# Reworked prologue of a two-layer LoRA/MoE kernel: paired small-weight transposes over four PSUM banks, adapter transposes interleaved with the x transposes, and reordered first steps of batch zero

A Trainium2 kernel in raw Bass, reviewed for correctness before it was run.

## The reference

~~~python
import numpy as np
import jax
import jax.numpy as jnp
def _softmax(x, axis=-1):
    return jax.nn.softmax(x, axis=axis)
def _gelu(x):
    return jax.nn.gelu(x, approximate=True)
def _silu(x):
    return jax.nn.silu(x)
def _sigmoid(x):
    return jax.nn.sigmoid(x)
def _layernorm(x, axis=-1, eps=1e-05):
    m = jnp.mean(x, axis=axis, keepdims=True)
    v = jnp.var(x, axis=axis, keepdims=True)
    return (x - m) / jnp.sqrt(v + eps)
def _scatter_add(tgt, idx, src, axis=0):
    return tgt.at[idx].add(src)
def _segment_sum(src, seg, n):
    return jax.ops.segment_sum(src, seg, n)
kernel_name = 'mk_cond_resid_d2_seqx_r2_091e92'
def setup_inputs(seed: int=0):
    np.random.seed(seed)
    _w = jnp.asarray
    def _rec_inputs():
        import jax
        import jax.numpy as jnp
        _rk = jax.random.key(seed)
        x = -7.109e-05 + 0.9999 * jax.random.normal(jax.random.fold_in(_rk, 1), (8, 512, 2048), jnp.float32)
        _lenS = 512 - jax.random.randint(jax.random.fold_in(_rk, 7), (8,), 0, max(1, 512 // 4) + 1, jnp.int32)
        _lenS2 = 512 - jax.random.randint(jax.random.fold_in(_rk, 8), (8,), 0, max(1, 512 // 4) + 1, jnp.int32)
        itok_B_4_50 = jax.random.randint(jax.random.fold_in(_rk, 11), (8,), 4, 51, jnp.int32)
        itok_B_0_7 = jax.random.randint(jax.random.fold_in(_rk, 12), (8,), 0, 8, jnp.int32)
        return (x, itok_B_4_50, itok_B_0_7)
    x, itok_B_4_50, itok_B_0_7 = _rec_inputs()
    def _L0_cond_setup():
        import jax, jax.numpy as jnp
        import numpy as np
        RANK = 16
        ALPHA = 16.0
        SCALING = ALPHA / RANK
        key = jax.random.key(seed)
        k1, k2, k3, k4 = jax.random.split(key, 4)
        batch, n_tok, d_in, d_out, n_adapters, rank = (8, 1024, 2048, 2048, 64, RANK)
        x = jax.random.normal(k1, (batch, n_tok, d_in), dtype=jnp.float32)
        A = jax.random.normal(k2, (n_adapters, d_out, rank), dtype=jnp.float32) * 0.02
        B = jax.random.normal(k3, (n_adapters, rank, d_in), dtype=jnp.float32)
        adapter_ids = jax.random.randint(k4, (batch,), 0, n_adapters, dtype=jnp.int32)
        return {'x': x, 'A': A, 'B': B, 'adapter_ids': adapter_ids}
    _L0_cond_all = _L0_cond_setup()
    _L0_cond_in = {k: v for k, v in _L0_cond_all.items() if k in ('A', 'B')}
    del _L0_cond_all
    def _L1_cond_setup():
        import jax, jax.numpy as jnp
        import numpy as np
        TOP_K = 2
        LANG_BIAS = 5.0
        SCALING = 32.0 / 16.0
        LANGUAGE_PAD_ID = -1
        key = jax.random.key(seed)
        ks = jax.random.split(key, 6)
        B, T, D, O, E, R = (4, 1024, 2048, 2048, 8, 16)
        x = jax.random.normal(ks[0], (B, T, D), dtype=jnp.float32)
        language_ids = jax.random.randint(ks[1], (B,), 0, E).astype(jnp.int64)
        W = jax.random.normal(ks[2], (O, D), dtype=jnp.float32) * (1.0 / np.sqrt(D))
        Wr = jax.random.normal(ks[3], (E, D), dtype=jnp.float32) * (1.0 / np.sqrt(D))
        A = jax.random.normal(ks[4], (E, R, D), dtype=jnp.float32) * (1.0 / np.sqrt(D))
        Bm = jax.random.normal(ks[5], (O, R), dtype=jnp.float32) * 0.0
        Bm = jnp.broadcast_to(Bm, (E, O, R)) + jax.random.normal(ks[5], (E, O, R), dtype=jnp.float32) * 0.02
        return {'x': x, 'language_ids': language_ids, 'W': W, 'Wr': Wr, 'A': A, 'B': Bm}
    _L1_cond_all = _L1_cond_setup()
    _L1_cond_in = {k: v for k, v in _L1_cond_all.items() if k in ('W', 'Wr', 'A', 'B')}
    del _L1_cond_all
    return {'x': x, 'itok_B_4_50': itok_B_4_50, 'itok_B_0_7': itok_B_0_7, 'L0_cond_A': _L0_cond_in['A'], 'L0_cond_B': _L0_cond_in['B'], 'L1_cond_W': _L1_cond_in['W'], 'L1_cond_Wr': _L1_cond_in['Wr'], 'L1_cond_A': _L1_cond_in['A'], 'L1_cond_B': _L1_cond_in['B']}
def reference(x, itok_B_4_50, itok_B_0_7, L0_cond_A, L0_cond_B, L1_cond_W, L1_cond_Wr, L1_cond_A, L1_cond_B):
    import jax
    import jax.numpy as jnp
    def _L0_cond_ref(x, A, B, adapter_ids):
        import jax, jax.numpy as jnp
        import numpy as np
        RANK = 16
        ALPHA = 16.0
        SCALING = ALPHA / RANK
        B_req = B[adapter_ids]
        A_req = A[adapter_ids]
        Bx = jnp.einsum('bni,bri->bnr', x, B_req)
        out = jnp.einsum('bnr,bor->bno', Bx, A_req)
        return out * SCALING
    def _L1_cond_ref(x, language_ids, W, Wr, A, B):
        import jax, jax.numpy as jnp
        import numpy as np
        TOP_K = 2
        LANG_BIAS = 5.0
        SCALING = 32.0 / 16.0
        LANGUAGE_PAD_ID = -1
        base = jnp.einsum('btd,od->bto', x, W)
        E = Wr.shape[0]
        logits = jnp.einsum('btd,ed->bte', x.astype(jnp.float32), Wr.astype(jnp.float32))
        expert_targets = language_ids
        valid = expert_targets >= 0
        tgt = jnp.where(valid, expert_targets, 0)
        bias = jax.nn.one_hot(tgt, E, dtype=logits.dtype) * LANG_BIAS
        bias = jnp.where(valid[:, None], bias, 0.0)
        logits = logits + bias[:, None, :]
        topw, topi = jax.lax.top_k(logits, TOP_K)
        weights = jax.nn.softmax(topw, axis=-1)
        gates = jnp.sum(jax.nn.one_hot(topi, E, dtype=weights.dtype) * weights[..., None], axis=-2)
        gates = gates.astype(x.dtype)
        h = jnp.einsum('btd,erd->bter', x, A)
        lora_out = jnp.einsum('bter,bte,eor->bto', h, gates, B)
        return base + SCALING * lora_out
    x = x + _L0_cond_ref(x, L0_cond_A, L0_cond_B, itok_B_4_50)
    x = x + _L1_cond_ref(x, itok_B_0_7, L1_cond_W, L1_cond_Wr, L1_cond_A, L1_cond_B)
    return x
_drawn_inputs = setup_inputs
def setup_inputs(seed=0):
    import zlib
    import numpy as np
    out = dict(_drawn_inputs(seed))
    spreads = {}
    factors = {}
    for name, (base, spread) in spreads.items():
        noise = np.random.default_rng([zlib.crc32(name.encode()), seed]).standard_normal(out[name].shape)
        drawn = base * np.exp(spread * noise) if base else spread * noise
        out[name] = jnp.asarray(drawn.astype(out[name].dtype))
    for name, factor in factors.items():
        out[name] = (out[name] * factor).astype(out[name].dtype)
    return out
~~~

## The kernel before

This version passed the check below.

~~~python
import concourse.bass as bass
from concourse import mybir
from contextlib import ExitStack
class Count:
    def __init__(self, sem, per, start=0, step=1):
        self.sem, self.per, self.start, self.step = sem, per, start, step
    def after(self, batch, n):
        return (batch * self.per + (self.start + n)) * self.step
def adapted_moe_lora_kernel(nc, x, adapter_ids, language_ids, A0, B0, W, Wr, A, Bm, out):
    f32, f32r, i32, u32 = mybir.dt.float32, mybir.dt.float32r, mybir.dt.int32, mybir.dt.uint32
    ALU = mybir.AluOpType
    ACT = mybir.ActivationFunctionType
    P = 128
    NB, T, D = x.shape
    NAD, _, R = A0.shape
    E = Wr.shape[0]
    LANG_BIAS, SCALING = 5.0, 2.0
    KT = D // P
    TT = T // P
    CW = 512
    NC = D // CW
    OJ = CW // P
    ER = E * R
    NAUX = ER + E
    AW = NAUX + R
    LOW = 256
    PPC = KT + 1
    PIECES = NC * PPC
    RING = 4
    AHEAD = RING - 1
    PAIRS = NC * KT // 2
    WBUF = 4
    XQ = 4
    NXQ = KT // XQ
    assert NB * R == P and ER == P and PIECES % RING == 0 and PAIRS % WBUF == 0 and TT == OJ == 4
    wt_scr = nc.dram_tensor("wt_scr", (NC, KT // 2, P, 2, CW), f32, kind="Internal").ap()
    g_scr = nc.dram_tensor("g_scr", (2, P, D + NAUX), f32, kind="Internal").ap()
    ctx = ExitStack()
    with ctx:
        def sem(name):
            return ctx.enter_context(nc.semaphore(name))
        def sb(name, shape, dt, c=ctx):
            return c.enter_context(nc.sbuf_tensor(name, shape, dt))
        ident = sb("ident", [P, P], f32)
        iota = sb("iota", [P, E], f32)
        bias = sb("bias", [P, NB, E], f32)
        awb = sb("awb", [P, KT, 2, AW], f32r)
        b0t = sb("b0t", [P, KT, P], f32)
        bt = sb("bt", [P, D], f32)
        xst = [sb(f"xst{i}", [P, TT, XQ * P], f32) for i in range(2)]
        w32 = [sb(f"w32_{i}", [P, 2, CW], f32) for i in range(WBUF)]
        wst = sb("wst", [P, RING, CW], f32)
        c_diag = sem("c_diag")
        d_x = [sem(f"d_x{i}") for i in range(2)]
        d_raw = [sem(f"d_raw{i}") for i in range(WBUF)]
        x_in = [Count(s, NXQ // 2, step=16) for s in d_x]
        x_v = x.rearrange("b (t p) n -> b p t n", p=P)
        raw_v = W.rearrange("(c j p) (m n) -> c m p j n", c=NC, p=P, n=2 * P)
        def raw_load(e, b, n):
            if n >= WBUF:
                e.wait_ge(c_wt, 2 * (n - WBUF) + 2)
            c, m = divmod(n, KT // 2)
            e.dma_start(raw(n), raw_v[c, m]).then_inc(d_raw[n % WBUF], 16)
        def add_identity(e, b, c, k):
            j, n = k - OJ * c, (c * KT + k) // 2
            if 0 <= j < OJ:
                e.wait_ge(d_raw[n % WBUF], 16 * (n // WBUF + 1))
                block = raw(n)[:, j, k % 2 * P:(k % 2 + 1) * P]
                e.tensor_tensor(out=block, in0=block, in1=ident[:, :], op=ALU.add).then_inc(c_diag, 1)
        def raw(n):
            return w32[n % WBUF][:, :, :].rearrange("p a n -> p (a n)").rearrange("p (j n) -> p j n", j=OJ)
        pa = ctx.enter_context(nc.psum_tensor("pa", [P, TT, CW], f32))
        GB, WB, XB = 1, 2, 3
        xh = sb("xh", [P, KT, T], f32r)
        xl = sb("xl", [P, KT, T], f32r)
        ost = sb("ost", [P, TT, CW], f32)
        a0h = sb("a0h", [P, KT, P], f32r)
        a0l = sb("a0l", [P, KT, P], f32r)
        g48 = sb("g48", [P, D + NAUX], f32r)
        st48 = sb("st48", [P, TT, P], f32)
        x_tp = Count(sem("s_tp"), KT)
        x_hi = Count(sem("s_xh"), KT)
        x_lo = Count(sem("s_xl"), KT)
        d_bn = sem("d_bn")
        bn = ost[:, :, :].rearrange("p t n -> p (t n)").rearrange("p (e j r) -> p e j r", e=E, j=KT)
        bnj = xst[1][:, :, :].rearrange("p t n -> p (t n)").rearrange("p (j n) -> p j n", j=KT)
        class Steps:
            def __init__(self):
                self.queues = {n: [] for n in ("pe", "act", "dve", "sp")}
            def add(self, engine, step, *args):
                self.queues[engine].append((step, args))
            def run(self, engine, e, b):
                for step, args in self.queues[engine]:
                    step(e, b, *args)
        G_ROWS = ((0, 0), (R, 0), (2 * R, 1))
        def first(b):
            return isinstance(b, int) and b == 0
        def x_bank(b, k):
            return WB if first(b) and k % 2 == 0 else XB
        def x_load(e, b, q):
            if q >= 2 or not first(b):
                e.wait_ge(x_tp.sem, x_tp.after(b, (q - 1) * XQ))
            e.dma_start(xst[q % 2][:, :, :],
                        x_v[bass.ds(b, 1), :, :, q * XQ * P:(q + 1) * XQ * P].rearrange("a p t n -> p (a t) n"))\
             .then_inc(x_in[q % 2].sem, 16)
        def x_transpose(e, b, k):
            q = k // XQ
            if k % XQ == 0:
                e.wait_ge(x_in[q % 2].sem, x_in[q % 2].after(b, q // 2 + 1))
            ahead = 2 if first(b) else 1
            if k >= ahead or not first(b):
                e.wait_ge(x_lo.sem, x_lo.after(b, k + 1 - ahead))
            for t in range(TT):
                last = e.transpose(pa[:, x_bank(b, k), t * P:(t + 1) * P], xst[q % 2][:, t, k % XQ * P:(k % XQ + 1) * P],
                                   ident[:, :])
            last.then_inc(x_tp.sem, 1)
        def x_split_hi(e, b, k):
            e.wait_ge(x_tp.sem, x_tp.after(b, k + 1))
            e.copy(xh[:, k, :], pa[:, x_bank(b, k), :]).then_inc(x_hi.sem, 1)
        def x_split_lo(e, b, k):
            e.wait_ge(x_hi.sem, x_hi.after(b, k + 1))
            e.tensor_tensor(out=xl[:, k, :], in0=pa[:, x_bank(b, k), :], in1=xh[:, k, :].bitcast(f32),
                            op=ALU.subtract).then_inc(x_lo.sem, 1)
        def x_block(s, k, shift):
            for engine, step in (("pe", x_transpose), ("act", x_split_hi), ("dve", x_split_lo)):
                s.add(engine, lambda e, b, k, step=step: step(e, b + shift, k), k)
        s1 = ExitStack()
        with s1:
            an = sb("an", [P, D], f32, s1)
            wrn = sb("wrn", [E, D], f32, s1)
            b0n = sb("b0n", [P, D], f32, s1)
            a0p = sb("a0p", [P, KT, NB, R], f32, s1)
            ids = sb("ids", [1, NB], i32, s1)
            lid = sb("lid", [P, NB], i32, s1)
            lidf = sb("lidf", [P, NB], f32, s1)
            ioi = sb("ioi", [P, E], i32, s1)
            xp = [s1.enter_context(nc.psum_tensor(f"xp{i}", [P, CW], f32)) for i in range(2)]
            ap = [s1.enter_context(nc.psum_tensor(f"ap{i}", [P, CW], f32)) for i in range(2)]
            wst_row = wst[:, :, :].rearrange("p a n -> p (a n)")
            a0n = wst_row.rearrange("p (b j r) -> p b j r", b=NB, j=KT)
            a0t = wst_row
            d_a0, c_a0p, c_at, c_ac, c_ah, c_al = (sem(n) for n in ("d_a0", "c_a0p", "c_at", "c_ac", "c_ah", "c_al"))
            d_ids, d_lid, d_a, d_b0 = (sem(n) for n in ("d_ids", "d_lid", "d_a", "d_b0"))
            c_pool, c_xp, c_xd, c_b0, c_lang = (sem(n) for n in ("c_pool", "c_xp", "c_xd", "c_b0", "c_lang"))
            def w_small_transpose(e, b, k):
                if k == 0:
                    e.wait_ge(d_a, 32)
                    e.wait_ge(d_b0, 16 * NB)
                if k >= 2:
                    e.wait_ge(c_xd, k - 1)
                cols = slice(k * P, (k + 1) * P)
                e.transpose(xp[k % 2][:, 0:ER], an[:, cols], ident[:, :])
                e.transpose(xp[k % 2][:, ER:NAUX], wrn[:, cols], ident[0:E, 0:E])
                e.transpose(xp[k % 2][:, NAUX:NAUX + P], b0n[:, cols], ident[:, :]).then_inc(c_xp, 1)
            def w_small_hi(e, b, k):
                e.wait_ge(c_xp, k + 1)
                e.copy(awb[:, k, 0, 0:NAUX], xp[k % 2][:, 0:NAUX])
                e.copy(b0t[:, k, :], xp[k % 2][:, NAUX:NAUX + P]).then_inc(c_b0, 1)
            def w_small_lo(e, b, k):
                e.wait_ge(c_b0, k + 1)
                e.tensor_tensor(out=awb[:, k, 1, 0:NAUX], in0=xp[k % 2][:, 0:NAUX],
                                in1=awb[:, k, 0, 0:NAUX].bitcast(f32), op=ALU.subtract).then_inc(c_xd, 1)
            def small_block(s, k):
                for engine, step in (("pe", w_small_transpose), ("act", w_small_hi), ("dve", w_small_lo)):
                    s.add(engine, step, k)
            def a0_order(e, b):
                e.wait_ge(d_a0, 16 * NB)
                e.tensor_copy(a0p[:, :, :, :], a0n.rearrange("p b j r -> p j b r")).then_inc(c_a0p, 1)
            def a0_transpose(e, b, g):
                if g == 0:
                    e.wait_ge(c_a0p, 1)
                if 2 <= g < 6:
                    e.wait_ge(c_ac, g - 1)
                if g == 4:
                    e.wait_ge(c_ac, 4)
                if g >= 6:
                    e.wait_ge(c_al, g - 5)
                for m in range(4):
                    at = 4 * (g % 4) + m
                    block = a0p[:, at, :, :].rearrange("p b r -> p (b r)") if g < 4 else a0t[:, at * P:(at + 1) * P]
                    last = e.transpose(ap[g % 2][:, m * P:(m + 1) * P], block, ident[:, :])
                last.then_inc(c_at, 1)
            def a0_copy(e, b, g):
                e.wait_ge(c_at, g + 1)
                e.copy(a0t.rearrange("c (p j) -> c j p", j=KT)[:, 4 * g:4 * g + 4, :],
                       ap[g % 2][:, :].rearrange("c (j p) -> c j p", j=4)).then_inc(c_ac, 1)
            def a0_hi(e, b, g):
                e.wait_ge(c_at, 4 + g + 1)
                e.copy(a0h[:, 4 * g:4 * g + 4, :].rearrange("p k n -> p (k n)"), ap[g % 2][:, :]).then_inc(c_ah, 1)
            def a0_lo(e, b, g):
                e.wait_ge(c_ah, g + 1)
                e.tensor_tensor(out=a0l[:, 4 * g:4 * g + 4, :].rearrange("p k n -> p (k n)"), in0=ap[g % 2][:, :],
                                in1=a0h[:, 4 * g:4 * g + 4, :].rearrange("p k n -> p (k n)").bitcast(f32),
                                op=ALU.subtract).then_inc(c_al, 1)
            start = Steps()
            for k in range(KT):
                if k >= KT // 2:
                    small_block(start, 2 * k - KT)
                    small_block(start, 2 * k - KT + 1)
                x_block(start, k, 0)
                if k % XQ == XQ - 1 and k // XQ + 2 < NXQ:
                    start.add("act", x_load, k // XQ + 2)
            start.add("dve", a0_order)
            for g in range(4):
                start.add("pe", a0_transpose, g)
                start.add("act", a0_copy, g)
            for g in range(4):
                start.add("pe", a0_transpose, 4 + g)
                start.add("act", a0_hi, g)
                start.add("dve", a0_lo, g)
            for k in range(OJ):
                start.add("dve", lambda e, b, k: add_identity(e, b, 0, k), k)
            with nc.Block() as block:
                @block.gpsimd
                def _(e):
                    e.memset(ident[:, :], 0.0).then_inc(c_pool, 1)
                    e.iota(ioi[:, :], pattern=[[1, E]], base=0, channel_multiplier=0).then_inc(c_pool, 1)
                    e.wait_ge(c_pool, 2)
                    e.affine_select(out=ident[:, :], in_=ident[:, :], compare_op=ALU.not_equal, fill=1.0, base=0,
                                    pattern=[[-1, P]], channel_multiplier=1).then_inc(c_pool, 1)
                    e.tensor_copy(iota[:, :], ioi[:, :]).then_inc(c_pool, 1)
                    e.memset(g48[:, :].bitcast(f32), 0.0)
                    e.memset(st48[:, :, :], 0.0)
                @block.sync
                def _(e):
                    e.dma_start(an[:, :], A.rearrange("e r d -> (e r) d")).then_inc(d_a, 16)
                    e.dma_start(wrn[:, :], Wr).then_inc(d_a, 16)
                    for q in range(2):
                        e.dma_start(xst[q][:, :, :], x_v[0, :, :, q * XQ * P:(q + 1) * XQ * P]).then_inc(d_x[q], 16)
                    for n in range(WBUF):
                        raw_load(e, 0, n)
                    e.dma_start(bn, Bm.rearrange("e (p j) r -> p e j r", p=P)).then_inc(d_bn, 16)
                @block.scalar
                def _(e):
                    e.dma_start(ids[:, :], adapter_ids.rearrange("(a n) -> a n", a=1)).then_inc(d_ids, 16)
                    e.dma_start(lid[:, :], language_ids.rearrange("(a n) -> a n", a=1).to_broadcast([P, NB]))\
                     .then_inc(d_lid, 16)
                    e.wait_ge(d_ids, 16)
                    adapter = [e.value_load(ids[0:1, b:b + 1], min_val=0, max_val=NAD - 1) for b in range(NB)]
                    for b, a in enumerate(adapter):
                        e.dma_start(b0n[b * R:(b + 1) * R, :], B0[bass.ds(a, 1), :, :].rearrange("a r d -> (a r) d"))\
                         .then_inc(d_b0, 16)
                    for b, a in enumerate(adapter):
                        e.dma_start(a0n[:, b, :, :], A0[bass.ds(a, 1), :, :].rearrange("a (p j) r -> p (a j) r", p=P))\
                         .then_inc(d_a0, 16)
                    start.run("act", e, 0)
                    e.wait_ge(c_b0, KT)
                    e.copy(awb[:, :, 0, NAUX:AW], b0t[:, :, 0:R]).then_inc(c_b0, 1)
                @block.vector
                def _(e):
                    e.wait_ge(c_pool, 4)
                    e.wait_ge(d_lid, 16)
                    e.tensor_copy(lidf[:, :], lid[:, :]).then_inc(c_lang, 1)
                    e.wait_ge(c_lang, 1)
                    e.tensor_tensor(out=bias[:, :, :], in0=iota[:, :].unsqueeze(1).to_broadcast([P, NB, E]),
                                    in1=lidf[:, :].unsqueeze(2).to_broadcast([P, NB, E]), op=ALU.is_equal)\
                     .then_inc(c_lang, 1)
                    e.wait_ge(c_lang, 2)
                    e.tensor_scalar(bias[:, :, :], bias[:, :, :], LANG_BIAS, None, ALU.mult).then_inc(c_lang, 1)
                    start.run("dve", e, 0)
                    e.wait_ge(c_b0, KT + 1)
                    e.tensor_tensor(out=awb[:, :, 1, NAUX:AW], in0=b0t[:, :, 0:R],
                                    in1=awb[:, :, 0, NAUX:AW].bitcast(f32), op=ALU.subtract).then_inc(c_xd, 1)
                @block.tensor
                def _(e):
                    e.wait_ge(c_pool, 3)
                    start.run("pe", e, 0)
        gs = sb("gs", [P, 2, CW], f32r)
        gx = sb("gx", [P, 2, NAUX], f32)
        wh = sb("wh", [P, RING, CW], f32r)
        wl = sb("wl", [P, RING, CW], f32r)
        bxt = sb("bxt", [P, T], f32r)
        aux = sb("aux", [P, TT, AW], f32)
        auxl = sb("auxl", [P, TT, AW], f32)
        lg = sb("lg", [P, TT, E], f32)
        mx = sb("mx", [P, TT, E], f32)
        ix = sb("ix", [P, TT, E], u32)
        ixf = sb("ixf", [P, TT, 2], f32)
        df = sb("df", [P, TT], f32)
        ex = sb("ex", [P, TT], f32)
        den = sb("den", [P, TT], f32)
        rec = sb("rec", [P, TT], f32)
        wt2 = sb("wt2", [P, TT, 2], f32)
        oh = sb("oh", [P, TT, 2, E], f32)
        ohw = sb("ohw", [P, TT, 2, E], f32)
        gate = sb("gate", [P, TT, E], f32)
        hg = auxl[:, :, 0:ER]
        hgh = sb("hgh", [P, T], f32r)
        hgl = sb("hgl", [P, T], f32r)
        acc = [ctx.enter_context(nc.psum_tensor(f"acc{t}", [P, CW], f32)) for t in range(TT)]
        c_wt, c_wc, c_gx, c_gm, c_gh, c_gl, d_gs, d_g48 = (
            sem(n) for n in ("c_wt", "c_wc", "c_gx", "c_gm", "c_gh", "c_gl", "d_gs", "d_g48"))
        c_bt, c_bnj = sem("c_bt"), sem("c_bnj")
        d_wst = [sem(f"d_wst{i}") for i in range(2)]
        s_w = [sem(f"s_w{i}") for i in range(WBUF)]
        s_o = [sem(f"s_o{t}") for t in range(TT)]
        s_g = sem("s_g")
        s_z = sem("s_z")
        w_in = [Count(s, PAIRS // WBUF, -(PAIRS // WBUF), step=16) for s in s_w]
        o_out = [Count(s, NC, 1, step=16) for s in s_o]
        g_in = Count(s_g, 3, -3, step=16)
        made_hi = Count(sem("s_wh"), PIECES)
        made_lo = Count(sem("s_wl"), PIECES)
        used = Count(sem("s_pe"), PIECES, AHEAD + 1)
        summed = Count(sem("s_acc"), NC * TT)
        ev_act = Count(sem("s_eva"), NC * TT // 2, 2)
        ev_dve = Count(sem("s_evd"), NC * TT // 2, 2)
        aux_pe = Count(sem("s_aux"), 4)
        aux_act = Count(sem("s_axa"), 6)
        aux_dve = Count(sem("s_axd"), 13 + 2 * TT)
        b0_act = Count(sem("s_b0a"), 1)
        b0_dve = Count(sem("s_b0d"), 1, 1)
        def chunk_tile(c, t):
            return TT // 2 * c + t // 2 + 1
        def w_load(e, b, n):
            c, kk = divmod(n % PAIRS, KT // 2)
            gone = n - WBUF
            if first(b):
                e.wait_ge(c_wt, 2 * gone + 2)
                e.wait_ge(d_wst[n % 2], 16 * (n % PAIRS // 2 + 1))
            else:
                pieces = gone // (KT // 2) * PPC + gone % (KT // 2) * 2 + 2
                e.wait_ge(made_lo.sem, made_lo.after(b, pieces))
            e.dma_start(w32[n % WBUF][:, :, :], wt_scr[c, kk]).then_inc(w_in[n % WBUF].sem, 16)
        def w_source(b, c, k):
            if k == KT:
                return bt[:, c * CW:(c + 1) * CW]
            return wst[:, k % RING, :] if first(b) else w32[k // 2 % WBUF][:, k % 2, :]
        def w_split_hi(e, b, c, k):
            i = c * PPC + k
            if k < KT and first(b):
                e.wait_ge(c_wc, c * KT + k + 1)
            elif k == KT and first(b):
                e.wait_ge(c_bt, KT // 2)
            elif k < KT and k % 2 == 0:
                n = c * KT // 2 + k // 2
                e.wait_ge(w_in[n % WBUF].sem, w_in[n % WBUF].after(b, n // WBUF + 1))
            e.wait_ge(used.sem, used.after(b, i + 1 - RING))
            e.copy(wh[:, i % RING, :], w_source(b, c, k)).then_inc(made_hi.sem, 1)
        def w_split_lo(e, b, c, k):
            i = c * PPC + k
            e.wait_ge(made_hi.sem, made_hi.after(b, i + 1))
            e.tensor_tensor(out=wl[:, i % RING, :], in0=w_source(b, c, k), in1=wh[:, i % RING, :].bitcast(f32),
                            op=ALU.subtract).then_inc(made_lo.sem, 1)
        def w_transpose(e, b, c, k):
            w, n = c * KT + k, (c * KT + k) // 2
            if k % 2 == 0:
                e.wait_ge(d_raw[n % WBUF], 16 * (n // WBUF + 1))
            if 0 <= k - OJ * c < OJ:
                e.wait_ge(c_diag, k + 1)
            if w == RING:
                e.wait_ge(aux_dve.sem, aux_dve.after(b, 1))
            if w:
                e.wait_ge(c_wc, w)
            else:
                e.wait_ge(x_lo.sem, x_lo.after(0, KT))
            for j in range(OJ):
                last = e.transpose(pa[:, WB, j * P:(j + 1) * P], raw(n)[:, j, k % 2 * P:(k % 2 + 1) * P], ident[:, :])
            last.then_inc(c_wt, 1)
        def w_copy(e, b, c, k):
            w = c * KT + k
            e.wait_ge(c_wt, w + 1)
            if w >= RING:
                e.wait_ge(d_wst[w // 2 % 2], 16 * (w // 4))
                e.wait_ge(made_lo.sem, (w - RING) // KT * PPC + (w - RING) % KT + 1)
            e.copy(wst[:, k % RING, :], pa[:, WB, :]).then_inc(c_wc, 1)
        def w_store(e, b, n):
            c, m = divmod(n, KT // 2)
            e.wait_ge(c_wc, 2 * n + 2)
            e.dma_start(wt_scr[c, m], wst[:, n % 2 * 2:n % 2 * 2 + 2, :]).then_inc(d_wst[n % 2], 16)
        def g_aux(e, b):
            for k in range(KT):
                for s, w in enumerate((a0h, a0l)):
                    last = e.matmul(pa[:, GB, 0:2 * AW], w[:, k, :], awb[:, k, :, :].rearrange("p s n -> p (s n)"),
                                    start=k + s == 0, stop=k == KT - 1 and s == 1)
            last.then_inc(c_gm, 1)
        def g_aux_lo(e, b):
            e.wait_ge(c_gm, 1)
            e.copy(gx[:, 1, :], pa[:, GB, AW:AW + NAUX]).then_inc(c_gx, 1)
        def g_aux_sum(e, b):
            e.wait_ge(c_gx, 1)
            e.tensor_tensor(out=gx[:, 0, :], in0=pa[:, GB, 0:NAUX], in1=gx[:, 1, :], op=ALU.add).then_inc(c_gx, 1)
        def g_products(e, b, c, k):
            i = c * PPC + k
            if k == 0:
                e.wait_ge(c_gl, c + 1)
            e.wait_ge(made_lo.sem, made_lo.after(b, i + 1))
            s = i % RING
            e.matmul(pa[:, GB, :], a0h[:, k, :], wh[:, s, :], start=k == 0, stop=False)
            e.matmul(pa[:, GB, :], a0h[:, k, :], wl[:, s, :], start=False, stop=False)
            last = e.matmul(pa[:, GB, :], a0l[:, k, :], wh[:, s, :], start=False, stop=k == KT - 1)
            if k == KT - 1:
                last.then_inc(c_gm, 1)
        def g_round(r):
            return (pa[:, GB, :], CW, (r - 1) * CW) if r else (gx[:, 0, :], NAUX, D)
        def g_hi(e, b, r):
            source, n, _ = g_round(r)
            e.wait_ge(c_gm, r + 1) if r else e.wait_ge(c_gx, 2)
            if r:
                e.wait_ge(d_gs, 32 * r)
                e.wait_ge(d_g48, 48 * r)
            e.copy(gs[:, 0, 0:n], source).then_inc(c_gh, 1)
        def g_lo(e, b, r):
            source, n, _ = g_round(r)
            e.wait_ge(c_gh, r + 1)
            e.tensor_tensor(out=gs[:, 1, 0:n], in0=source, in1=gs[:, 0, 0:n].bitcast(f32), op=ALU.subtract)\
             .then_inc(c_gl, 1)
        def g_out(e, b, r):
            _, n, at = g_round(r)
            e.wait_ge(c_gl, r + 1)
            for row, part in G_ROWS:
                e.dma_start(g48[row:row + R, at:at + n].bitcast(f32), gs[0:R, part, 0:n].bitcast(f32))\
                 .then_inc(d_g48, 16)
            for part in range(2):
                e.dma_start(g_scr[part, :, at:at + n], gs[:, part, 0:n].bitcast(f32)).then_inc(d_gs, 16)
        def bt_transpose(e, b, q):
            if q == 0:
                e.wait_ge(c_bnj, E)
                wait_aux(e, b, dve=4)
            else:
                e.wait_ge(c_bt, 2 * q)
            for j in range(4):
                last = e.transpose(pa[:, XB, j * P:(j + 1) * P], bnj[:, 4 * q + j, :], ident[:, :])
            last.then_inc(c_bt, 1)
        def bt_copy(e, b, q):
            e.wait_ge(c_bt, 2 * q + 1)
            e.copy(bt[:, :].rearrange("c (p j) -> c j p", j=KT)[:, 4 * q:4 * q + 4, :],
                   pa[:, XB, :].rearrange("c (j p) -> c j p", j=4)).then_inc(c_bt, 1)
        def scratch_done(e, b):
            e.wait_ge(d_gs, 32 * (NC + 1))
            for s in d_wst:
                e.wait_ge(s, 16 * PAIRS // 2)
        def three_products(e, o, h, l, s, start):
            e.matmul(o, h, wh[:, s, :], start=start, stop=False)
            e.matmul(o, h, wl[:, s, :], start=False, stop=False)
            return e.matmul(o, l, wh[:, s, :], start=False, stop=False)
        def products(e, b, c, k):
            i = c * PPC + k
            if first(b) and k == 0:
                g_products(e, b, c, 0)
            if first(b) and k + 1 < KT:
                g_products(e, b, c, k + 1)
            e.wait_ge(made_lo.sem, made_lo.after(b, i + 1))
            if k == KT and c == 0:
                e.wait_ge(aux_dve.sem, aux_dve.after(b, aux_dve.per))
            for t in range(TT):
                toks = slice(t * P, (t + 1) * P)
                if k == 0:
                    ev = (ev_dve, ev_act)[t % 2]
                    e.wait_ge(ev.sem, ev.after(b, chunk_tile(c - 1, t)))
                if k < KT:
                    last = three_products(e, acc[t][:, :], xh[:, k, toks], xl[:, k, toks], i % RING, k == 0)
                else:
                    last = three_products(e, acc[t][:, :], hgh[:, toks], hgl[:, toks], i % RING, False)
                if t == TT - 1:
                    last.then_inc(used.sem, 1)
                if k == KT:
                    if first(b) and t == 0:
                        e.wait_ge(d_g48, 48 * (c + 2))
                    e.matmul(acc[t][:, :], bxt[:, toks], g48[:, c * CW:(c + 1) * CW], start=False, stop=True)\
                     .then_inc(summed.sem, 1)
        def evacuate(e, b, c, t):
            e.wait_ge(summed.sem, summed.after(b, c * TT + t + 1))
            e.wait_ge(o_out[t].sem, o_out[t].after(b, c))
            if t % 2:
                e.copy(ost[:, t, :], acc[t][:, :]).then_inc(ev_act.sem, 1)
            else:
                e.tensor_copy(ost[:, t, :], acc[t][:, :]).then_inc(ev_dve.sem, 1)
        def store(e, b, c, t):
            ev = (ev_dve, ev_act)[t % 2]
            e.wait_ge(ev.sem, ev.after(b, chunk_tile(c, t)))
            e.dma_start(out[bass.ds(b, 1), t * P:(t + 1) * P, c * CW:(c + 1) * CW].rearrange("a p n -> p (a n)"),
                        ost[:, t, :]).then_inc(o_out[t].sem, 16)
        def g_load(e, b):
            e.wait_ge(summed.sem, summed.after(b, 0))
            for row, part in G_ROWS:
                e.dma_start(g48[row:row + R, :].bitcast(f32), g_scr[part, bass.ds(b * R, R), :]).then_inc(s_g, 16)
        def aux_sums(e, b):
            e.wait_ge(b0_dve.sem, b0_dve.after(b, 0))
            for t in range(TT):
                toks = slice(t * P, (t + 1) * P)
                if first(b) and t == GB:
                    e.wait_ge(c_gx, 2)
                if first(b) and t == WB:
                    e.wait_ge(c_wc, RING)
                for k in range(KT):
                    if t == 0:
                        e.wait_ge(x_lo.sem, x_lo.after(b, k + 1))
                    passes = [(xh, 2 * AW), (xl, LOW)]
                    for m, (w, n) in enumerate(passes if k < KT - 1 else passes[::-1]):
                        last = e.matmul(pa[:, t, 0:n], w[:, k, toks],
                                        awb[:, k, :, :].rearrange("p s n -> p (s n)")[:, 0:n],
                                        start=k + m == 0, stop=k == KT - 1 and m == 1)
            last.then_inc(aux_pe.sem, 1)
        def wait_aux(e, b, pe=0, act=0, dve=0):
            for count, n in ((aux_pe, pe), (aux_act, act), (aux_dve, dve)):
                if n:
                    e.wait_ge(count.sem, count.after(b, n))
        def act_1(e, b):
            wait_aux(e, b, pe=1)
            e.copy(auxl[:, :, :], pa[:, :, AW:2 * AW]).then_inc(aux_act.sem, 1)
        def dve_1(e, b):
            wait_aux(e, b, act=1)
            e.tensor_tensor(out=aux[:, :, :], in0=pa[:, :, 0:AW], in1=auxl[:, :, :], op=ALU.add)\
             .then_inc(aux_dve.sem, 1)
        def act_2(e, b):
            wait_aux(e, b, dve=1)
            e.copy(st48[:, :, 0:R].bitcast(f32r), aux[:, :, NAUX:AW]).then_inc(aux_act.sem, 1)
            e.copy(st48[:, :, 2 * R:3 * R].bitcast(f32r), aux[:, :, NAUX:AW]).then_inc(aux_act.sem, 1)
        def dve_2(e, b):
            wait_aux(e, b, act=2)
            e.tensor_tensor(out=st48[:, :, R:2 * R], in0=aux[:, :, NAUX:AW], in1=st48[:, :, 0:R], op=ALU.subtract)\
             .then_inc(aux_dve.sem, 1)
        def pe_2(e, b):
            wait_aux(e, b, act=3, dve=2)
            for t in range(TT):
                last = e.transpose(pa[:, 0, t * P:(t + 1) * P], st48[:, t, :], ident[:, :])
            last.then_inc(aux_pe.sem, 1)
        def act_3(e, b):
            wait_aux(e, b, pe=2)
            e.copy(bxt[:, :], pa[:, 0, :]).then_inc(aux_act.sem, 1)
        def pe_3(e, b):
            wait_aux(e, b, act=4)
            if first(b):
                e.wait_ge(d_g48, 48)
            else:
                e.wait_ge(s_g, g_in.after(b, 3))
            for t in range(TT):
                last = e.matmul(pa[:, t // 2 * XB, t % 2 * NAUX:(t % 2 + 1) * NAUX], bxt[:, t * P:(t + 1) * P], g48[:, D:D + NAUX], start=True, stop=True)
            last.then_inc(aux_pe.sem, 1)
        def dve_3(e, b):
            wait_aux(e, b, pe=3)
            for m in range(2):
                e.tensor_tensor(out=aux[:, 2 * m:2 * m + 2, 0:NAUX], in0=aux[:, 2 * m:2 * m + 2, 0:NAUX],
                                in1=pa[:, m * XB, 0:2 * NAUX].rearrange("p (t n) -> p t n", t=2), op=ALU.add)\
                 .then_inc(aux_dve.sem, 1)
            wait_aux(e, b, dve=4)
            e.tensor_tensor(out=lg[:, :, :], in0=aux[:, :, ER:NAUX],
                            in1=bias[:, bass.ds(b, 1), :].to_broadcast([P, TT, E]), op=ALU.add)\
             .then_inc(aux_dve.sem, 1)
            wait_aux(e, b, dve=5)
            e.sem_inc(s_z, 1)
            for t in range(TT):
                e.max(mx[:, t, :], lg[:, t, :]).then_inc(aux_dve.sem, 1)
            wait_aux(e, b, dve=5 + TT)
            e.tensor_tensor(out=df[:, :], in0=mx[:, :, 1], in1=mx[:, :, 0], op=ALU.subtract).then_inc(aux_dve.sem, 1)
            for t in range(TT):
                e.max_index(ix[:, t, :], mx[:, t, :], lg[:, t, :]).then_inc(aux_dve.sem, 1)
        N3 = 6 + 2 * TT
        def act_4(e, b):
            wait_aux(e, b, dve=6 + TT)
            e.activation(ex[:, :], df[:, :], ACT.Exp).then_inc(aux_act.sem, 1)
        def dve_4(e, b):
            wait_aux(e, b, dve=N3)
            e.tensor_copy(ixf[:, :, :], ix[:, :, 0:2]).then_inc(aux_dve.sem, 1)
            wait_aux(e, b, act=5)
            e.tensor_scalar(den[:, :], ex[:, :], 1.0 / SCALING, 1.0 / SCALING, ALU.mult, ALU.add)\
             .then_inc(aux_dve.sem, 1)
            wait_aux(e, b, dve=N3 + 1)
            e.tensor_tensor(out=oh[:, :, :, :],
                            in0=iota[:, :].unsqueeze(1).unsqueeze(1).to_broadcast([P, TT, 2, E]),
                            in1=ixf[:, :, :].unsqueeze(3).to_broadcast([P, TT, 2, E]), op=ALU.is_equal)\
             .then_inc(aux_dve.sem, 1)
            wait_aux(e, b, dve=N3 + 2)
            e.reciprocal(wt2[:, :, 0], den[:, :]).then_inc(aux_dve.sem, 1)
            wait_aux(e, b, dve=N3 + 4)
            e.tensor_tensor(out=wt2[:, :, 1], in0=wt2[:, :, 0], in1=ex[:, :], op=ALU.mult).then_inc(aux_dve.sem, 1)
            wait_aux(e, b, dve=N3 + 5)
            e.tensor_tensor(out=ohw[:, :, :, :], in0=oh[:, :, :, :],
                            in1=wt2[:, :, :].unsqueeze(3).to_broadcast([P, TT, 2, E]), op=ALU.mult)\
             .then_inc(aux_dve.sem, 1)
        def dve_5(e, b):
            wait_aux(e, b, dve=N3 + 6)
            e.tensor_tensor(out=gate[:, :, :], in0=ohw[:, :, 0, :], in1=ohw[:, :, 1, :], op=ALU.add)\
             .then_inc(aux_dve.sem, 1)
            wait_aux(e, b, dve=N3 + 7)
            for t in range(TT):
                last = e.tensor_tensor(out=hg[:, t, :].rearrange("p (e r) -> p e r", e=E),
                                       in0=aux[:, t, 0:ER].rearrange("p (e r) -> p e r", e=E),
                                       in1=gate[:, t, :].unsqueeze(2).to_broadcast([P, E, R]), op=ALU.mult)
                last.then_inc(aux_dve.sem, 1)
        N5 = N3 + 7 + TT
        def pe_4(e, b):
            wait_aux(e, b, dve=N5)
            for t in range(TT):
                last = e.transpose(pa[:, 0, t * P:(t + 1) * P], hg[:, t, :], ident[:, :])
            last.then_inc(aux_pe.sem, 1)
        def act_5(e, b):
            wait_aux(e, b, pe=4)
            e.copy(hgh[:, :], pa[:, 0, :]).then_inc(aux_act.sem, 1)
        def dve_6(e, b):
            wait_aux(e, b, act=6)
            e.tensor_tensor(out=hgl[:, :], in0=pa[:, 0, :], in1=hgh[:, :].bitcast(f32), op=ALU.subtract)\
             .then_inc(aux_dve.sem, 1)
        aux_dve.per = N5 + 1
        def next_b0_hi(e, b):
            wait_aux(e, b, pe=1)
            e.copy(awb[:, :, 0, NAUX:AW], b0t[:, :, bass.ds((b + 1) * R, R)]).then_inc(b0_act.sem, 1)
        def next_b0_lo(e, b):
            e.wait_ge(b0_act.sem, b0_act.after(b, 1))
            e.tensor_tensor(out=awb[:, :, 1, NAUX:AW], in0=b0t[:, :, bass.ds((b + 1) * R, R)],
                            in1=awb[:, :, 0, NAUX:AW].bitcast(f32), op=ALU.subtract).then_inc(b0_dve.sem, 1)
        AUX_AT = {1: (("pe", pe_2), ("act", act_3)),
                  3: (("pe", pe_3), ("dve", dve_3)),
                  5: (("act", act_4), ("dve", dve_4)),
                  7: (("dve", dve_5),),
                  9: (("pe", pe_4), ("act", act_5), ("dve", dve_6))}
        pieces = [(c, k) for c in range(NC) for k in range(PPC)]
        def make(s, i):
            if i < PIECES and pieces[i][1] < KT:
                c, k = pieces[i]
                s.add("pe", w_transpose, c, k)
                s.add("act", w_copy, c, k)
                if k % 2:
                    n = (c * KT + k) // 2
                    if n + WBUF < PAIRS:
                        s.add("sp", raw_load, n + WBUF)
                    s.add("sp", w_store, n)
        def split(s, i, zero, more):
            if i < PIECES:
                c, k = pieces[i]
                s.add("act", w_split_hi, c, k)
                s.add("dve", w_split_lo, c, k)
                n = (c * KT + k) // 2
                if k < KT and k % 2 and (n + WBUF >= PAIRS if zero else more or n + WBUF < PAIRS):
                    s.add("sp", w_load, n + WBUF)
        def batch(zero=False, more=True):
            s = Steps()
            if zero:
                for i in range(RING):
                    make(s, i)
                s.add("pe", g_aux)
                for engine, step in (("act", g_aux_lo), ("dve", g_aux_sum)):
                    s.add(engine, step)
                for engine, step in (("act", g_hi), ("dve", g_lo), ("sp", g_out)):
                    s.add(engine, step, 0)
            for i in range(AHEAD):
                split(s, i, zero, more)
            s.add("pe", aux_sums)
            for engine, step in (("act", act_1), ("dve", dve_1), ("act", act_2), ("dve", dve_2)):
                s.add(engine, step)
            for i, (c, k) in enumerate(pieces):
                if zero:
                    make(s, i + RING)
                    if i + RING + 2 < PIECES and pieces[i + RING + 2][1] < KT:
                        s.add("dve", add_identity, *pieces[i + RING + 2])
                split(s, i + AHEAD, zero, more)
                s.add("pe", products, c, k)
                if zero and c == 0 and 8 <= k < 8 + KT // 4:
                    s.add("pe", bt_transpose, k - 8)
                    s.add("act", bt_copy, k - 8)
                if zero and k == KT - 2:
                    for engine, step in (("act", g_hi), ("dve", g_lo), ("sp", g_out)):
                        s.add(engine, step, c + 1)
                if c == 0:
                    for engine, step in AUX_AT.get(k, ()):
                        s.add(engine, step)
                if more and c == 1 and k == 0:
                    s.add("act", next_b0_hi)
                    s.add("dve", next_b0_lo)
                    for q in range(2):
                        s.add("act", lambda e, b, q: x_load(e, b + 1, q), q)
                if more and c == NC - 1 and k < KT:
                    x_block(s, k, 1)
                    if k % XQ == XQ - 1 and k // XQ + 2 < NXQ:
                        s.add("act", lambda e, b, q: x_load(e, b + 1, q), k // XQ + 2)
                if k == KT:
                    for t in range(TT):
                        s.add(("dve", "act")[t % 2], evacuate, c, t)
                    for t in range(TT):
                        s.add("sp", store, c, t)
            if zero:
                s.add("sp", scratch_done)
            if more:
                s.add("sp", lambda e, b: g_load(e, b + 1))
            return s
        zeroth, body, final = batch(zero=True), batch(), batch(more=False)
        def run(engine, e):
            zeroth.run(engine, e, 0)
            with e.Fori(1, NB - 1) as b:
                body.run(engine, e, b)
            final.run(engine, e, NB - 1)
        def begin(e, *counts):
            for count in counts:
                e.sem_inc(count.sem, count.start * count.step)
        with nc.Block() as block:
            @block.gpsimd
            def _(e):
                e.wait_ge(d_bn, 16)
                for m in range(E):
                    e.tensor_copy(bnj[:, :, m * R:(m + 1) * R], bn[:, m, :, :]).then_inc(c_bnj, 1)
            @block.sync
            def _(e):
                begin(e, *o_out)
                run("sp", e)
                for t in range(TT):
                    e.wait_ge(o_out[t].sem, o_out[t].after(NB, 0))
            @block.scalar
            def _(e):
                begin(e, ev_act)
                run("act", e)
            @block.vector
            def _(e):
                begin(e, ev_dve, b0_dve)
                run("dve", e)
            @block.tensor
            def _(e):
                begin(e, used)
                run("pe", e)
_INS = ["x", "itok_B_4_50", "itok_B_0_7", "L0_cond_A", "L0_cond_B", "L1_cond_W", "L1_cond_Wr", "L1_cond_A", "L1_cond_B"]
_OUTS = [((8, 512, 2048), "float32")]
def kernel(**inputs):
    import numpy as _np
    import concourse.bacc as _bacc
    from concourse import mybir as _mybir
    from concourse.bass_utils import run_bass_kernel_spmd as _run
    nc = _bacc.Bacc("TRN2", target_bir_lowering=False, num_devices=1)
    arrays, args = {}, []
    for name in _INS:
        a = _np.ascontiguousarray(inputs[name])
        arrays[f"in_{name}_dram"] = a
        args.append(nc.dram_tensor(f"in_{name}_dram", a.shape, _mybir.dt.from_np(a.dtype), kind="ExternalInput").ap())
    for i, (shape, dtype) in enumerate(_OUTS):
        dt = _mybir.dt.from_np(_np.dtype(dtype))
        args.append(nc.dram_tensor(f"out_{i}_dram", shape, dt, kind="ExternalOutput").ap())
    adapted_moe_lora_kernel(nc, *args)
    r = _run(nc, [arrays], core_ids=[0])
    return r.results[0]["out_0_dram"]
~~~

## The change

The change shortens the start-up of the kernel. Small-weight transposes go two k-blocks at a time through a four-bank `xp`, so each copy and subtract covers two blocks. The A0 transposes move to the idle banks 0 and 1 of `pa` and are interleaved with the x transposes, and the later x loads are issued from the sync queue. In batch zero, `g_aux` runs right after the first W transpose, and the first main products run before W transpose 4 and the first two G products, so the tensor engine waits less.

~~~diff
--- before.py
+++ after.py
@@ -133,37 +133,42 @@
             ids = sb("ids", [1, NB], i32, s1)
             lid = sb("lid", [P, NB], i32, s1)
             lidf = sb("lidf", [P, NB], f32, s1)
             ioi = sb("ioi", [P, E], i32, s1)
-            xp = [s1.enter_context(nc.psum_tensor(f"xp{i}", [P, CW], f32)) for i in range(2)]
-            ap = [s1.enter_context(nc.psum_tensor(f"ap{i}", [P, CW], f32)) for i in range(2)]
+            xp = s1.enter_context(nc.psum_tensor("xp", [P, 4, CW], f32))
             wst_row = wst[:, :, :].rearrange("p a n -> p (a n)")
             a0n = wst_row.rearrange("p (b j r) -> p b j r", b=NB, j=KT)
             a0t = wst_row
             d_a0, c_a0p, c_at, c_ac, c_ah, c_al = (sem(n) for n in ("d_a0", "c_a0p", "c_at", "c_ac", "c_ah", "c_al"))
             d_ids, d_lid, d_a, d_b0 = (sem(n) for n in ("d_ids", "d_lid", "d_a", "d_b0"))
             c_pool, c_xp, c_xd, c_b0, c_lang = (sem(n) for n in ("c_pool", "c_xp", "c_xd", "c_b0", "c_lang"))
-            def w_small_transpose(e, b, k):
-                if k == 0:
+            def w_small_transpose(e, b, m):
+                if m == 0:
                     e.wait_ge(d_a, 32)
                     e.wait_ge(d_b0, 16 * NB)
-                if k >= 2:
-                    e.wait_ge(c_xd, k - 1)
-                cols = slice(k * P, (k + 1) * P)
-                e.transpose(xp[k % 2][:, 0:ER], an[:, cols], ident[:, :])
-                e.transpose(xp[k % 2][:, ER:NAUX], wrn[:, cols], ident[0:E, 0:E])
-                e.transpose(xp[k % 2][:, NAUX:NAUX + P], b0n[:, cols], ident[:, :]).then_inc(c_xp, 1)
-            def w_small_hi(e, b, k):
-                e.wait_ge(c_xp, k + 1)
-                e.copy(awb[:, k, 0, 0:NAUX], xp[k % 2][:, 0:NAUX])
-                e.copy(b0t[:, k, :], xp[k % 2][:, NAUX:NAUX + P]).then_inc(c_b0, 1)
-            def w_small_lo(e, b, k):
-                e.wait_ge(c_b0, k + 1)
-                e.tensor_tensor(out=awb[:, k, 1, 0:NAUX], in0=xp[k % 2][:, 0:NAUX],
+                if m >= 2:
+                    e.wait_ge(c_xd, m - 1)
+                for k in (2 * m, 2 * m + 1):
+                    cols = slice(k * P, (k + 1) * P)
+                    e.transpose(xp[:, k % 4, 0:ER], an[:, cols], ident[:, :])
+                    e.transpose(xp[:, k % 4, ER:NAUX], wrn[:, cols], ident[0:E, 0:E])
+                    last = e.transpose(xp[:, k % 4, NAUX:NAUX + P], b0n[:, cols], ident[:, :])
+                last.then_inc(c_xp, 1)
+            def two(m):
+                return slice(2 * m, 2 * m + 2), slice(m % 2 * 2, m % 2 * 2 + 2)
+            def w_small_hi(e, b, m):
+                k, bank = two(m)
+                e.wait_ge(c_xp, m + 1)
+                e.copy(awb[:, k, 0, 0:NAUX], xp[:, bank, 0:NAUX])
+                e.copy(b0t[:, k, :], xp[:, bank, NAUX:NAUX + P]).then_inc(c_b0, 1)
+            def w_small_lo(e, b, m):
+                k, bank = two(m)
+                e.wait_ge(c_b0, m + 1)
+                e.tensor_tensor(out=awb[:, k, 1, 0:NAUX], in0=xp[:, bank, 0:NAUX],
                                 in1=awb[:, k, 0, 0:NAUX].bitcast(f32), op=ALU.subtract).then_inc(c_xd, 1)
-            def small_block(s, k):
+            def small_blocks(s, m):
                 for engine, step in (("pe", w_small_transpose), ("act", w_small_hi), ("dve", w_small_lo)):
-                    s.add(engine, step, k)
+                    s.add(engine, step, m)
             def a0_order(e, b):
                 e.wait_ge(d_a0, 16 * NB)
                 e.tensor_copy(a0p[:, :, :, :], a0n.rearrange("p b j r -> p j b r")).then_inc(c_a0p, 1)
             def a0_transpose(e, b, g):
@@ -177,38 +182,37 @@
                     e.wait_ge(c_al, g - 5)
                 for m in range(4):
                     at = 4 * (g % 4) + m
                     block = a0p[:, at, :, :].rearrange("p b r -> p (b r)") if g < 4 else a0t[:, at * P:(at + 1) * P]
-                    last = e.transpose(ap[g % 2][:, m * P:(m + 1) * P], block, ident[:, :])
+                    last = e.transpose(pa[:, g % 2, m * P:(m + 1) * P], block, ident[:, :])
                 last.then_inc(c_at, 1)
             def a0_copy(e, b, g):
                 e.wait_ge(c_at, g + 1)
                 e.copy(a0t.rearrange("c (p j) -> c j p", j=KT)[:, 4 * g:4 * g + 4, :],
-                       ap[g % 2][:, :].rearrange("c (j p) -> c j p", j=4)).then_inc(c_ac, 1)
+                       pa[:, g % 2, :].rearrange("c (j p) -> c j p", j=4)).then_inc(c_ac, 1)
             def a0_hi(e, b, g):
                 e.wait_ge(c_at, 4 + g + 1)
-                e.copy(a0h[:, 4 * g:4 * g + 4, :].rearrange("p k n -> p (k n)"), ap[g % 2][:, :]).then_inc(c_ah, 1)
+                e.copy(a0h[:, 4 * g:4 * g + 4, :].rearrange("p k n -> p (k n)"), pa[:, g % 2, :]).then_inc(c_ah, 1)
             def a0_lo(e, b, g):
                 e.wait_ge(c_ah, g + 1)
-                e.tensor_tensor(out=a0l[:, 4 * g:4 * g + 4, :].rearrange("p k n -> p (k n)"), in0=ap[g % 2][:, :],
+                e.tensor_tensor(out=a0l[:, 4 * g:4 * g + 4, :].rearrange("p k n -> p (k n)"), in0=pa[:, g % 2, :],
                                 in1=a0h[:, 4 * g:4 * g + 4, :].rearrange("p k n -> p (k n)").bitcast(f32),
                                 op=ALU.subtract).then_inc(c_al, 1)
             start = Steps()
             for k in range(KT):
+                if k == KT // 2:
+                    start.add("dve", a0_order)
                 if k >= KT // 2:
-                    small_block(start, 2 * k - KT)
-                    small_block(start, 2 * k - KT + 1)
+                    small_blocks(start, k - KT // 2)
                 x_block(start, k, 0)
-                if k % XQ == XQ - 1 and k // XQ + 2 < NXQ:
-                    start.add("act", x_load, k // XQ + 2)
-            start.add("dve", a0_order)
-            for g in range(4):
-                start.add("pe", a0_transpose, g)
-                start.add("act", a0_copy, g)
-            for g in range(4):
-                start.add("pe", a0_transpose, 4 + g)
-                start.add("act", a0_hi, g)
-                start.add("dve", a0_lo, g)
+                g = k - KT // 2
+                if 0 <= g < 4:
+                    start.add("pe", a0_transpose, g)
+                    start.add("act", a0_copy, g)
+                elif g >= 4:
+                    start.add("pe", a0_transpose, g)
+                    start.add("act", a0_hi, g - 4)
+                    start.add("dve", a0_lo, g - 4)
             for k in range(OJ):
                 start.add("dve", lambda e, b, k: add_identity(e, b, 0, k), k)
             with nc.Block() as block:
                 @block.gpsimd
@@ -226,8 +230,10 @@
                     e.dma_start(an[:, :], A.rearrange("e r d -> (e r) d")).then_inc(d_a, 16)
                     e.dma_start(wrn[:, :], Wr).then_inc(d_a, 16)
                     for q in range(2):
                         e.dma_start(xst[q][:, :, :], x_v[0, :, :, q * XQ * P:(q + 1) * XQ * P]).then_inc(d_x[q], 16)
+                    for q in range(2, NXQ):
+                        x_load(e, 0, q)
                     for n in range(WBUF):
                         raw_load(e, 0, n)
                     e.dma_start(bn, Bm.rearrange("e (p j) r -> p e j r", p=P)).then_inc(d_bn, 16)
                 @block.scalar
@@ -243,9 +249,9 @@
                     for b, a in enumerate(adapter):
                         e.dma_start(a0n[:, b, :, :], A0[bass.ds(a, 1), :, :].rearrange("a (p j) r -> p (a j) r", p=P))\
                          .then_inc(d_a0, 16)
                     start.run("act", e, 0)
-                    e.wait_ge(c_b0, KT)
+                    e.wait_ge(c_b0, KT // 2)
                     e.copy(awb[:, :, 0, NAUX:AW], b0t[:, :, 0:R]).then_inc(c_b0, 1)
                 @block.vector
                 def _(e):
                     e.wait_ge(c_pool, 4)
@@ -257,9 +263,9 @@
                      .then_inc(c_lang, 1)
                     e.wait_ge(c_lang, 2)
                     e.tensor_scalar(bias[:, :, :], bias[:, :, :], LANG_BIAS, None, ALU.mult).then_inc(c_lang, 1)
                     start.run("dve", e, 0)
-                    e.wait_ge(c_b0, KT + 1)
+                    e.wait_ge(c_b0, KT // 2 + 1)
                     e.tensor_tensor(out=awb[:, :, 1, NAUX:AW], in0=b0t[:, :, 0:R],
                                     in1=awb[:, :, 0, NAUX:AW].bitcast(f32), op=ALU.subtract).then_inc(c_xd, 1)
                 @block.tensor
                 def _(e):
@@ -383,8 +389,10 @@
         def g_products(e, b, c, k):
             i = c * PPC + k
             if k == 0:
                 e.wait_ge(c_gl, c + 1)
+                if c == 0:
+                    e.wait_ge(aux_dve.sem, aux_dve.after(b, 1))
             e.wait_ge(made_lo.sem, made_lo.after(b, i + 1))
             s = i % RING
             e.matmul(pa[:, GB, :], a0h[:, k, :], wh[:, s, :], start=k == 0, stop=False)
             e.matmul(pa[:, GB, :], a0h[:, k, :], wl[:, s, :], start=False, stop=False)
@@ -435,11 +443,11 @@
             e.matmul(o, h, wl[:, s, :], start=False, stop=False)
             return e.matmul(o, l, wh[:, s, :], start=False, stop=False)
         def products(e, b, c, k):
             i = c * PPC + k
-            if first(b) and k == 0:
+            if first(b) and k == 0 and c:
                 g_products(e, b, c, 0)
-            if first(b) and k + 1 < KT:
+            if first(b) and i and k + 1 < KT:
                 g_products(e, b, c, k + 1)
             e.wait_ge(made_lo.sem, made_lo.after(b, i + 1))
             if k == KT and c == 0:
                 e.wait_ge(aux_dve.sem, aux_dve.after(b, aux_dve.per))
@@ -626,11 +634,12 @@
                     s.add("sp", w_load, n + WBUF)
         def batch(zero=False, more=True):
             s = Steps()
             if zero:
-                for i in range(RING):
+                make(s, 0)
+                s.add("pe", g_aux)
+                for i in range(1, RING):
                     make(s, i)
-                s.add("pe", g_aux)
                 for engine, step in (("act", g_aux_lo), ("dve", g_aux_sum)):
                     s.add(engine, step)
                 for engine, step in (("act", g_hi), ("dve", g_lo), ("sp", g_out)):
                     s.add(engine, step, 0)
@@ -640,13 +649,18 @@
             for engine, step in (("act", act_1), ("dve", dve_1), ("act", act_2), ("dve", dve_2)):
                 s.add(engine, step)
             for i, (c, k) in enumerate(pieces):
                 if zero:
-                    make(s, i + RING)
+                    if i:
+                        make(s, i + RING)
                     if i + RING + 2 < PIECES and pieces[i + RING + 2][1] < KT:
                         s.add("dve", add_identity, *pieces[i + RING + 2])
                 split(s, i + AHEAD, zero, more)
                 s.add("pe", products, c, k)
+                if zero and not i:
+                    make(s, RING)
+                    for k2 in range(2):
+                        s.add("pe", g_products, 0, k2)
                 if zero and c == 0 and 8 <= k < 8 + KT // 4:
                     s.add("pe", bt_transpose, k - 8)
                     s.add("act", bt_copy, k - 8)
                 if zero and k == KT - 2:
~~~

## The check

The check is the build for the chip, then a run in the instruction-level simulator with its race detector on. The run must end, and the outputs must be finite and agree with the reference within bounds. The ways it can end:

A. it passes
B. a data race: two accesses to the same memory (SBUF, PSUM or DRAM) that nothing orders, a PSUM bank conflict among them
C. a semaphore race: a wait that different increments can meet, or an increment or clear that is not ordered with a wait and can change what the wait sees
D. deadlock or hang: instructions wait on each other for ever, whether the build finds the cycle, the simulator stops, or the run times out
E. NaN or inf turns up in an output or on the way
F. wrong values: finite, but they differ from the reference by more than the check allows
G. a read of memory that was never written or still holds another tile's data, or an access out of bounds
H. the build refuses the kernel: no space, an operand or instruction that the hardware rules do not allow, or a check of the builder such as low-precision accumulation
I. the chip stops the program with an error

## The review, before the run

**PSUM space and banks.** `pa` holds four banks and `xp` `[P, 4, CW]` the other four. `acc` takes those over after `s1` closes, the same total as before. In the prologue, `x_bank` gives only banks 2 and 3 of `pa`, and the A0 steps use `pa[:, g % 2, :]`, so they are disjoint.

**`xp` reuse.** Step m uses banks 0–1 or 2–3. For m >= 2 the PE waits `c_xd >= m - 1`, so `w_small_lo(m-2)` is done. That step waited `c_b0 >= m-1`, which covers both ACT reads of those banks. ACT and DVE never read one bank together. `two(m)` gives matching `[P, 2, n]` shapes, and `act_1` already reads several banks at once.

**Counts.**
- `c_xp` and `c_b0` each receive eight increments. ACT then waits for `KT // 2` = 8 and adds one; DVE waits for 9.
- `c_xd` is waited up to 6 and receives 9.

**A0 chain.**
- g = 2, 3 wait `c_ac >= 1, 2`; g = 4, 5 wait 4; g = 6, 7 wait `c_al >= 1, 2`. Each covers the last reader of its bank.
- `a0t` overwrites `a0n` in `wst` only after `c_at`, which follows `c_a0p`.
- `a0_order` sits on DVE after `x_split_lo(7)`. It waits on DMAs that ACT issues before its steps, so there is no cycle.
- The interleaved PE, ACT and DVE queues visit each k in the same order.

**x loads on sync.** q = 2 waits `x_tp >= 4` and q = 3 waits `x_tp >= 8`, so the old contents of `xst[q % 2]` have been consumed. PE waits for 32 on `d_x`. Raw and `bn` loads now come later, but the first eight x transposes need neither.

**`g_aux` earlier.** It writes `pa` bank 1 and reads `a0h`, `a0l` and `awb`. `w_transpose(0,0)` before it waits `c_diag >= 1`. That DVE increment follows `a0_lo(3)`, so bank 1 is free and A0 is split. The last `awb` low part is ordered only by the end of the first Block. The old version relied on that too, as did the `bnj` writes over `xst[1]`. `aux_sums` still waits `c_gx >= 2` before reusing bank 1.

**Least trusted place: `g_products(0,0)` now follows `products(0,0)`.** The `used` increment of `products(0,0)` no longer covers the G reads of `wh` and `wl` slot 0. `w_split_hi(0,4)` overwrites that slot and needs `used >= 5`, which is met before `g_products(0,0)` runs. Its own waits, including `c_wc >= 5`, therefore do not protect the slot.

ACT order does. At i = 1, `make(s, 5)` puts `w_copy(0,5)` ahead of `split(s, 4)`. `w_copy(0,5)` waits `c_wt >= 6`, raised by `w_transpose(0,5)`, which PE runs after both early G products. PE matmuls complete in order, so slot 0 is free. `w_split_lo(0,4)` follows `made_hi >= 5`. Slot 1 is safe because `g_products(0,1)` precedes `products(0,1)`.

**G coverage.** k = 0 and 1 come from the added steps. `products(0,k)` with k = 1..14 issues 2..15, and c >= 1 is unchanged. Each block runs once, with `start` at k = 0 and `stop` at 15. Nothing else writes bank 1 during the group: aux steps use 0 and 3, W transposes use 2, and `bt_transpose` uses 3. `w_transpose(0,4)` and the added wait both require `aux_dve >= 1`, so `dve_1` has read bank 1.

**Deadlock in batch zero.**
- `products(0,0)` needs `made_lo >= 1` and the initial `ev` credits of 2.
- `w_split_hi(0,3)` needs `used >= 4`, given by `begin`.
- `w_copy(0,4)` needs `c_wt >= 5`, `d_wst[0] >= 16` and `made_lo >= 1`, all from earlier work.
- `w_transpose(0,5)` needs `c_wc >= 5`, from that copy.

No cycle appears.

**Numerics and layout.** Operands and accumulation terms are unchanged; only issue order differs.

A 88%, B 5%, C 1%, D 2%, E 0.5%, F 1.5%, G 0.5%, H 1%, I 0.5%

Forecast: A

## The result

The version passed the check.

## Which parts matter

Each of these was run through the same check:

- the change without its part at lines 247 to 261 (from `e.wait_ge(c_b0, KT)`) of the kernel before: deadlocked ("DeadlockException: Deadlock detected! / simulate(): machine quiescent with 7 timeline(s) still parked — deadlock: /   core 0 I-274: parked on SemWait { wait: SyncWait { sync_type: semaphore, id: 124, ant_name: Some("c_b0"), wait_mode: sem_ge_imm, wait_value: Some(16), wait_reg: None }, receive_overhead_ns: 8 }")

## Why

The count is the place that a run decides. `small_blocks` now runs for m = 0..7, and each `w_small_hi` raises `c_b0` once, so `start.run("act", e, 0)` raises it 8 times where the version before raised it 16. The change lowers the later waits to match: ACT waits `e.wait_ge(c_b0, KT // 2)` = 8, its next copy makes 9, and DVE waits `KT // 2 + 1` = 9.

With that part left out the run deadlocked: "wait_mode: sem_ge_imm, wait_value: Some(16)" on `c_b0`. In ACT's code order the eight copies come first, then the wait for 16, then the only other copy that raises `c_b0`. ACT is therefore the waiter, and its own later copy holds the only increment left. That copy would reach only 9, so the wait could never be met. By the code, DVE's wait for 17 would be stuck too, but the printed text shows only one of the "7 timeline(s)".

The rest was read from the code. No run with any of it left out or altered is shown.

**Slot 0 of `wh` and `wl`.**
- On PE, batch zero now runs `products(0,0)`, then `w_transpose(0,4)`, then `g_products` for k = 0 and 1.
- `products(0,0)` raises `used` from 4 to 5 before the G product reads slot 0. `w_split_hi(0,4)` waits for just that 5.
- Its `c_wc` wait for 5 does not help either, because `w_transpose(0,4)` also precedes the G product.
- ACT's order closes the gap. `make(s, 5)` queues `w_copy(0,5)` before `split` of piece 4, and that copy waits `e.wait_ge(c_wt, w + 1)` = 6.
- The sixth `c_wt` comes from `w_transpose(0,5)`, which PE runs after both early G products. The Trainium skill's TensorE page says matmuls complete in program order.
- Queuing `split` ahead of `make` in that trip would remove this order and leave a race on slot 0 (not run).

**Bank 1 of `pa`.**
- `g_aux` now follows `w_transpose(0,0)`, which waits for `c_diag`. DVE raises `c_diag` only after `a0_lo(3)`, the last reader of bank 1 in the prologue.
- `aux_sums` waits `e.wait_ge(c_gx, 2)` before it reuses the bank at t = 1.
- `g_products(0,0)` waits for `aux_dve` 1, so `dve_1` has read the bank, and `act_1` before it. `w_transpose(0,4)`, just ahead on PE, already carries the same wait, so leaving the added one out should change nothing (not run).

**Banks of `xp`.** Step m reuses the pair of step m - 2 and waits `e.wait_ge(c_xd, m - 1)`. `w_small_lo` of step m - 2 raises that value after its own wait on `c_b0`, so both engines are finished with the pair.

**A0 through `pa[:, g % 2, :]`.** In the prologue `x_bank` returns only 2 or 3, so the interleaved transposes never share a bank with the x blocks.

**Coverage of G.** The guards `and c` and `and i` drop k = 0 and 1 from the first `products`, and the two added steps supply them. Dropping the guards without dropping the added steps would issue those products twice (not run).

The evidence does not settle whether the reordering saves time, nor which engines the other six parked timelines belong to.

## On a chip

The pass gives no timing, so whether the start-up is shorter on a chip is open; nothing shown settles it. The Trainium skill's PSUM page says that two engines in one bank and quadrant at the same time raise `PSUM_COLLISION` on the chip; that the interleaved steps keep apart rests here on the waits in the code and on the simulator's race detector.

## The review in hindsight

The forecast was right. The step that decided it was the trace of slot 0: the review saw that "The `used` increment of `products(0,0)` no longer covers the G reads", rejected the `c_wc` wait as protection, and found the real order in `w_copy(0,5)` with its wait for `c_wt` 6.

It also counted `c_b0` out as eight increments, then waits of 8 and 9. The run with the old waits kept agrees with that count, since it parks on `c_b0` for 16; it shows that 16 is not reached, not the exact number.

No real flaw was found. Its reliance on the end of the first Block for the last low part of `awb` was noted as inherited from a version that had passed.

## What to carry to other kernels

When steps are merged so that one increment covers two blocks, recount every wait on that semaphore, including waits outside the loop: here a wait left at 16 against 8 increments deadlocked. When a reader is moved behind the increment that used to release its buffer, look for another chain that holds the next writer back. On TensorE that chain may run through a later transpose, because the skill states that matmuls complete in program order.
